# Attention and adjacency stage: gathers of key/value rows signalled per chunk and issued from a GpSimd loop of their own, and a last pair of one tile

A Trainium2 kernel in raw Bass, reviewed for correctness before it was run.

## The reference

~~~python
import numpy as np
import jax
import jax.numpy as jnp
def _softmax(x, axis=-1):
    return jax.nn.softmax(x, axis=axis)
def _gelu(x):
    return jax.nn.gelu(x, approximate=True)
def _silu(x):
    return jax.nn.silu(x)
def _sigmoid(x):
    return jax.nn.sigmoid(x)
def _layernorm(x, axis=-1, eps=1e-05):
    m = jnp.mean(x, axis=axis, keepdims=True)
    v = jnp.var(x, axis=axis, keepdims=True)
    return (x - m) / jnp.sqrt(v + eps)
def _scatter_add(tgt, idx, src, axis=0):
    return tgt.at[idx].add(src)
def _segment_sum(src, seg, n):
    return jax.ops.segment_sum(src, seg, n)
kernel_name = 'mk_gnn_preln_d4_gnn_r16_9e0f8b'
def setup_inputs(seed: int=0):
    np.random.seed(seed)
    _w = jnp.asarray
    def _rec_inputs():
        import jax
        import jax.numpy as jnp
        _gk = jax.random.key(seed)
        x = -0.0001006 + 1 * jax.random.normal(jax.random.fold_in(_gk, 1), (6250, 96), jnp.float32)
        src = jax.random.randint(jax.random.fold_in(_gk, 2), (100000,), 0, 6250, jnp.int32)
        dst = jax.random.randint(jax.random.fold_in(_gk, 3), (100000,), 0, 6250, jnp.int32)
        _o = jnp.argsort(dst, stable=True)
        src = src[_o]
        dst = dst[_o]
        return (x, src, dst)
    x, src, dst = _rec_inputs()
    def _L0_gnn_setup():
        import jax, jax.numpy as jnp
        import numpy as np
        N_NODES = 3125
        N_EDGES = 50000
        D_MODEL = 96
        HEADS = 4
        key = jax.random.key(seed)
        ks = jax.random.split(key, 6)
        scale = 1.0 / np.sqrt(D_MODEL)
        return {'embeds': jax.random.normal(ks[0], (N_NODES, D_MODEL), dtype=jnp.float32), 'qW': jax.random.normal(ks[1], (D_MODEL, D_MODEL), dtype=jnp.float32) * scale, 'kW': jax.random.normal(ks[2], (D_MODEL, D_MODEL), dtype=jnp.float32) * scale, 'vW': jax.random.normal(ks[3], (D_MODEL, D_MODEL), dtype=jnp.float32) * scale, 'rows': jax.random.randint(ks[4], (N_EDGES,), 0, N_NODES, dtype=jnp.int32), 'cols': jax.random.randint(ks[5], (N_EDGES,), 0, N_NODES, dtype=jnp.int32)}
    _L0_gnn_all = _L0_gnn_setup()
    _L0_gnn_in = {k: v for k, v in _L0_gnn_all.items() if k in ('qW', 'kW', 'vW')}
    del _L0_gnn_all
    def _L1_gnn_setup():
        import jax, jax.numpy as jnp
        import numpy as np
        EPS = 1e-07
        BETA = 1.0
        key = jax.random.key(seed)
        k1, k2, k3, k4 = jax.random.split(key, 4)
        N, E, D_IN, D_OUT = (3125, 50000, 96, 96)
        feat = jax.random.normal(k1, (N, D_IN), dtype=jnp.float32)
        src = jax.random.randint(k2, (E,), 0, N, dtype=jnp.int32)
        dst = jax.random.randint(k3, (E,), 0, N, dtype=jnp.int32)
        W = jax.random.normal(k4, (D_IN, D_OUT), dtype=jnp.float32) / np.sqrt(D_IN)
        b = jnp.zeros((D_OUT,), dtype=jnp.float32)
        return {'feat': feat, 'src': src, 'dst': dst, 'W': W, 'b': b}
    _L1_gnn_all = _L1_gnn_setup()
    _L1_gnn_in = {k: v for k, v in _L1_gnn_all.items() if k in ('W', 'b')}
    del _L1_gnn_all
    def _L2_gnn_setup():
        import jax, jax.numpy as jnp
        import numpy as np
        K = 10
        ALPHA = 0.1
        BETA = 0.9
        N_NODES = 3125
        N_EDGES = 50000
        D_FEAT = 96
        key = jax.random.key(seed)
        k1, k2, k3 = jax.random.split(key, 3)
        x = jax.random.normal(k1, (N_NODES, D_FEAT), dtype=jnp.float32)
        row = jax.random.randint(k2, (N_EDGES,), 0, N_NODES, dtype=jnp.int64)
        col = jax.random.randint(k3, (N_EDGES,), 0, N_NODES, dtype=jnp.int64)
        edge_index = jnp.stack([row, col], axis=0)
        return {'x': x, 'edge_index': edge_index}
    _L2_gnn_all = _L2_gnn_setup()
    _L2_gnn_in = {k: v for k, v in _L2_gnn_all.items() if k in ()}
    del _L2_gnn_all
    def _L3_gnn_setup():
        import jax, jax.numpy as jnp
        import numpy as np
        N_NODES = 3125
        N_EDGES = 50000
        IN_DIM = 96
        HID = 96
        def _gcn_conv(x, src, dst, norm, W, b, n_nodes):
            xw = x @ W
            msg = xw[src] * norm[:, None]
            agg = jax.ops.segment_sum(msg, dst, num_segments=n_nodes)
            return agg + b
        key = jax.random.key(seed)
        k1, k2, k3, k4 = jax.random.split(key, 4)
        x = jax.random.normal(k1, (N_NODES, IN_DIM), dtype=jnp.float32)
        edge_index = jax.random.randint(k2, (2, N_EDGES), 0, N_NODES, dtype=jnp.int64)
        s1 = 1.0 / np.sqrt(IN_DIM)
        s2 = 1.0 / np.sqrt(HID)
        W1 = jax.random.normal(k3, (IN_DIM, HID), dtype=jnp.float32) * s1
        b1 = jnp.zeros((HID,), dtype=jnp.float32)
        W2 = jax.random.normal(k4, (HID, HID), dtype=jnp.float32) * s2
        b2 = jnp.zeros((HID,), dtype=jnp.float32)
        return {'x': x, 'edge_index': edge_index, 'W1': W1, 'b1': b1, 'W2': W2, 'b2': b2}
    _L3_gnn_all = _L3_gnn_setup()
    _L3_gnn_in = {k: v for k, v in _L3_gnn_all.items() if k in ('W1', 'b1', 'W2', 'b2')}
    del _L3_gnn_all
    return {'x': x, 'src': src, 'dst': dst, 'L0_gnn_qW': _L0_gnn_in['qW'], 'L0_gnn_kW': _L0_gnn_in['kW'], 'L0_gnn_vW': _L0_gnn_in['vW'], 'L1_gnn_W': _L1_gnn_in['W'], 'L1_gnn_b': _L1_gnn_in['b'], 'L3_gnn_W1': _L3_gnn_in['W1'], 'L3_gnn_b1': _L3_gnn_in['b1'], 'L3_gnn_W2': _L3_gnn_in['W2'], 'L3_gnn_b2': _L3_gnn_in['b2']}
def reference(x, src, dst, L0_gnn_qW, L0_gnn_kW, L0_gnn_vW, L1_gnn_W, L1_gnn_b, L3_gnn_W1, L3_gnn_b1, L3_gnn_W2, L3_gnn_b2):
    import jax
    import jax.numpy as jnp
    def _L0_gnn_ref(embeds, qW, kW, vW, rows, cols):
        import jax, jax.numpy as jnp
        import numpy as np
        N_NODES = 3125
        N_EDGES = 50000
        D_MODEL = 96
        HEADS = 4
        nvar, d = embeds.shape
        dh = d // HEADS
        e = rows.shape[0]
        q = (embeds[rows] @ qW).reshape(e, HEADS, dh)
        k = (embeds[cols] @ kW).reshape(e, HEADS, dh)
        v = (embeds[cols] @ vW).reshape(e, HEADS, dh)
        scores = jnp.clip(jnp.einsum('ehd,ehd->eh', q, k), -10.0, 10.0)
        exp_s = jnp.exp(scores)
        norms = jax.ops.segment_sum(exp_s, rows, num_segments=nvar)[rows]
        w = exp_s / (norms + 1e-08)
        res = jax.ops.segment_sum(w[:, :, None] * v, rows, num_segments=nvar).reshape(nvar, d)
        return embeds + res
    def _L1_gnn_ref(feat, src, dst, W, b):
        import jax, jax.numpy as jnp
        import numpy as np
        EPS = 1e-07
        BETA = 1.0
        N = feat.shape[0]
        m = jax.nn.relu(feat[src]) + EPS
        logits = BETA * m
        seg_max = jax.ops.segment_max(logits, dst, num_segments=N)
        ex = jnp.exp(logits - seg_max[dst])
        denom = jax.ops.segment_sum(ex, dst, num_segments=N)
        a = ex / denom[dst]
        msg = jax.ops.segment_sum(a * m, dst, num_segments=N)
        feats = feat + msg
        return feats @ W + b
    def _L2_gnn_ref(x, edge_index):
        import jax, jax.numpy as jnp
        import numpy as np
        K = 10
        ALPHA = 0.1
        BETA = 0.9
        N_NODES = 3125
        N_EDGES = 50000
        D_FEAT = 96
        n = x.shape[0]
        row, col = (edge_index[0], edge_index[1])
        ones = jnp.ones((edge_index.shape[1],), dtype=x.dtype)
        deg_row = jnp.maximum(jax.ops.segment_sum(ones, row, num_segments=n), 1.0)
        deg_col = jnp.maximum(jax.ops.segment_sum(ones, col, num_segments=n), 1.0)
        w = jax.lax.rsqrt(deg_row[row] * deg_col[col])
        def spmm(feat):
            msg = feat[col] * w[:, None]
            return jax.ops.segment_sum(msg, row, num_segments=n)
        h = x
        out = h
        for _ in range(K):
            out = spmm(out) * BETA + h * ALPHA
        theta = BETA ** K + ALPHA * sum((BETA ** i for i in range(K)))
        return out / jnp.asarray(theta, dtype=x.dtype)
    def _L3_gnn_ref(x, edge_index, W1, b1, W2, b2):
        import jax, jax.numpy as jnp
        import numpy as np
        N_NODES = 3125
        N_EDGES = 50000
        IN_DIM = 96
        HID = 96
        def _gcn_conv(x, src, dst, norm, W, b, n_nodes):
            xw = x @ W
            msg = xw[src] * norm[:, None]
            agg = jax.ops.segment_sum(msg, dst, num_segments=n_nodes)
            return agg + b
        n_nodes = x.shape[0]
        loops = jnp.arange(n_nodes, dtype=edge_index.dtype)
        src = jnp.concatenate([edge_index[0], loops])
        dst = jnp.concatenate([edge_index[1], loops])
        deg = jax.ops.segment_sum(jnp.ones(dst.shape, dtype=x.dtype), dst, num_segments=n_nodes)
        dinv = jnp.where(deg > 0, jax.lax.rsqrt(deg), 0.0)
        norm = dinv[src] * dinv[dst]
        h = jax.nn.relu(_gcn_conv(x, src, dst, norm, W1, b1, n_nodes))
        h = jax.nn.relu(_gcn_conv(h, src, dst, norm, W2, b2, n_nodes))
        return h
    edge_index = jnp.stack([src, dst])
    h = jnp.maximum(_layernorm(x, axis=-1), 0.0)
    x = x + _L0_gnn_ref(h, L0_gnn_qW, L0_gnn_kW, L0_gnn_vW, src, dst)
    h = jnp.maximum(_layernorm(x, axis=-1), 0.0)
    x = x + _L1_gnn_ref(h, src, dst, L1_gnn_W, L1_gnn_b)
    h = jnp.maximum(_layernorm(x, axis=-1), 0.0)
    x = x + _L2_gnn_ref(h, edge_index)
    h = jnp.maximum(_layernorm(x, axis=-1), 0.0)
    x = x + _L3_gnn_ref(h, edge_index, L3_gnn_W1, L3_gnn_b1, L3_gnn_W2, L3_gnn_b2)
    return x
_drawn_inputs = setup_inputs
def setup_inputs(seed=0):
    import zlib
    import numpy as np
    out = dict(_drawn_inputs(seed))
    spreads = {'L1_gnn_b': (0.0, 0.1), 'L3_gnn_b1': (0.0, 0.471), 'L3_gnn_b2': (0.0, 0.396)}
    factors = {}
    for name, (base, spread) in spreads.items():
        noise = np.random.default_rng([zlib.crc32(name.encode()), seed]).standard_normal(out[name].shape)
        drawn = base * np.exp(spread * noise) if base else spread * noise
        out[name] = jnp.asarray(drawn.astype(out[name].dtype))
    for name, factor in factors.items():
        out[name] = (out[name] * factor).astype(out[name].dtype)
    return out
~~~

## The kernel before

This version passed the check below.

Parts that the change does not touch are left out, as marked.

~~~python
from contextlib import ExitStack, contextmanager
import concourse.bass as bass
from concourse import mybir
ALU = mybir.AluOpType
ACT = mybir.ActivationFunctionType
AX = mybir.AxisListType
F32, F16, BF16, F8 = mybir.dt.float32, mybir.dt.float16, mybir.dt.bfloat16, mybir.dt.float8e4
I32, U8 = mybir.dt.int32, mybir.dt.uint8
P = 128
NODES, EDGES, D, HEADS = 6250, 100000, 96, 4
DH = D // HEADS
TILES = -(-NODES // P)
LAST = NODES - (TILES - 1) * P
GROUP = 2 * P
GROUPS = -(-NODES // GROUP)
WIDE = GROUPS * GROUP
PAIRS = (TILES + 1) // 2
BTILES = 2 * PAIRS
RUN = 36
CAP = P * RUN
SCAN = 125
COLS = EDGES // SCAN
CHUNK = 5
CHUNKS = GROUPS // CHUNK
AV = D + HEADS + 1
RING = 7
BODIES = TILES // RING
PANEL = TILES * P
LO = 2048.0
SCALE = 64.0
EXACT = 16.0
EPS_LN, EPS_ATT, EPS_MSG = 1e-5, 1e-8, 1e-7
STEPS, ALPHA, BETA = 10, 0.1, 0.9
THETA = BETA ** STEPS + ALPHA * sum(BETA ** i for i in range(STEPS))
class Sig:
    def __init__(self, ctx, nc, name):
        self.sem = ctx.enter_context(nc.semaphore(name))
        self.count = 0
        self.frames = []
    def now(self, more=0):
        value = self.count + more
        for i, per in self.frames:
            if per:
                value = i * per + value
        return self, value
    def by(self, ins, n=1):
        ins.then_inc(self.sem, n)
        self.count += n
        return self.now()
def wait(eng, *tokens):
    for sig, value in tokens:
        if not isinstance(value, int) or value > 0:
            eng.wait_ge(sig.sem, value)
def settle(eng, spare):
    eng.sem_inc(spare.sem, 1)
class Net:
    def __init__(self, nc, ctx):
        self.nc = nc
        self.v, self.a, self.pe, self.pool, self.sp = nc.vector, nc.scalar, nc.tensor, nc.gpsimd, nc.sync
        self.sigs = []
        def sig(name):
            self.sigs.append((name, Sig(ctx, nc, name)))
            return self.sigs[-1][1]
        self.sv, self.sa, self.se, self.sg = sig("sv"), sig("sa"), sig("se"), sig("sg")
        self.ld = sig("ld")
        self.eg = sig("eg")
        self.kv = [sig("kv0"), sig("kv1")]
        self.row = sig("row")
        self.spare = Sig(ctx, nc, "spare")
        self.used = sig("used")
        self.free = sig("free")
        self.done = sig("done")
        self.ring = [sig(f"ring{r}") for r in range(RING)]
        for s, start in ((self.se, 1), (self.used, RING - 1), (self.free, RING),
                         (self.done, RING)):
            self.pe.sem_inc(s.sem, start)
            s.count = start
    def buf(self, ctx, name, shape, dt):
        return ctx.enter_context(self.nc.sbuf_tensor(name, shape, dt))
    def bank(self, ctx, name, dt=F32):
        return ctx.enter_context(self.nc.psum_tensor(name, [P, 2048 // mybir.dt.size(dt)], dt))
    def V(self, ins):
        return self.sv.by(ins)
    def A(self, ins):
        return self.sa.by(ins)
    def E(self, ins):
        return self.se.by(ins)
    def G(self, ins):
        return self.sg.by(ins)
    def meet(self, *engines):
        own = [(self.v, self.sv), (self.a, self.sa), (self.pe, self.se), (self.pool, self.sg)]
        for e in engines:
            for _, s in own:
                wait(e, s.now())
    @contextmanager
    def loop(self, trips, **per):
        start = {n: s.count for n, s in self.sigs}
        if self.se.frames:
            for e in (self.v, self.a, self.pe, self.pool, self.sp):
                settle(e, self.spare)
        with self.nc.Fori(0, trips) as i:
            for n, s in self.sigs:
                s.frames.append((i, per.get(n, 0)))
            yield i
        found = {n: s.count - start[n] for n, s in self.sigs if s.count != start[n]}
        if found != per:
            raise ValueError(f"increments in one pass: {found}")
        for n, s in self.sigs:
            s.frames.pop()
            s.count = start[n] + trips * per.get(n, 0)
def over(ap, n):
    return ap.unsqueeze(2).to_broadcast([ap.shape[0], ap.shape[1], n])
def under(ap, n):
    return ap.unsqueeze(1).to_broadcast([ap.shape[0], n, ap.shape[1]])
def layernorm_relu(n, s):
    v, a = n.v, n.a
# ... lines 117 to 132 left out
def inv_sqrt(n, y, x, t):
# ... lines 134 to 136 left out
    return n.V(n.v.reciprocal(y[:], y[:]))
def linear(n, s, name, src, w, cols, bias, finish, **per):
    a, pe = n.a, n.pe
    rows_in = D + 1 if bias else D
    n.meet(n.v, a, pe, n.pool)
    with ExitStack() as ctx:
        tr = [n.bank(ctx, f"{name}_tr{i}") for i in range(2)]
        mm = [n.bank(ctx, f"{name}_mm{i}") for i in range(4)]
        def stage(i):
            n.A(a.activation(s.stage[:], src[:, bass.ds(RING * i, RING), :], ACT.Copy))
        def body(i, more):
            wait(pe, n.sa.now(), n.sv.now())
            before = n.se.now()
            moved = []
# ... lines 151 to 159 left out
            for j in range(RING):
# ... lines 161 to 164 left out
                o = mm[j % 4][:, 0:cols]
                t = n.E(pe.matmul(o, s.aT[0:rows_in, j * P:(j + 1) * P], w[0:rows_in, 0:cols], start=True, stop=True))
                ends.append(finish(i, j, o, t))
        stage(0)
        with n.loop(BODIES - 1, **per) as i:
            body(i, True)
        body(BODIES - 1, False)
    n.meet(n.v, a, pe, n.pool)
def load_edges(n, s, src_in, dst_in):
    v, pe, sp = n.v, n.pe, n.sp
    with ExitStack() as ctx:
# ... lines 176 to 178 left out
        first_f = n.buf(ctx, "first_f", [1, GROUPS], F32)
        first = n.buf(ctx, "first", [1, GROUPS], I32)
        pc = n.bank(ctx, "pc")
        sp.dma_start(dall[:], dst_in.rearrange("(p e) -> p e", p=SCAN)).then_inc(n.eg.sem, 16)
        n.eg.count += 16
        wait(v, n.eg.now())
        for g in range(GROUPS):
# ... lines 186 to 188 left out
        wait(pe, t)
        t = n.E(pe.matmul(pc[0:1, 0:GROUPS], s.ones[0:SCAN, 0:1], below[:], start=True, stop=True))
        wait(v, t)
        t = n.V(v.tensor_scalar(first_f[:], pc[0:1, 0:GROUPS], float(EDGES - CAP), None, ALU.min))
        wait(v, t)
        t = n.V(v.tensor_copy(first[:], first_f[:]))
        wait(sp, t)
        for g in range(GROUPS):
            at = sp.value_load(first[0:1, g:g + 1], min_val=0, max_val=EDGES - CAP)
            for buf_, arr in ((s.es, src_in), (s.ed, dst_in)):
                sp.dma_start(buf_[:, g, :], arr[bass.ds(at, CAP)].rearrange("(p r) -> p r", p=P)).then_inc(n.eg.sem, 16)
        n.eg.count += 32 * GROUPS
    return n.eg.now()
def bucket_edges(n, s):
    v, a, pe, pool = n.v, n.a, n.pe, n.pool
    with ExitStack() as ctx:
# ... lines 205 to 220 left out
        t = n.G(pool.iota(base[:], [[GROUP, GROUPS]], base=0, channel_multiplier=0,
                          allow_small_or_imprecise_dtypes=True))
        wait(v, t)
        t = n.V(v.memset(keep[:], 1.0))
# ... lines 225 to 241 left out
        flat = "p k r -> p (k r)"
        def count(g, k):
            of_g = bass.ds(g, 1)
            n.meet(pool)
            wait(v, n.sv.now(), n.sg.now(), n.sa.now(-1))
            t = n.V(v.tensor_tensor(bt[k][:, :, 1:RUN + 1], over(s.count1[:, 0:TILES], RUN),
                                    under(tile1[:, of_g, :].rearrange("p g r -> p (g r)"), TILES), ALU.is_equal))
# ... lines 249 to 258 left out
        def place(g, k, t_vals, t_before, later=1):
            wait(v, t_before, n.sv.now(), n.se.now(-later))
            t = n.V(v.tensor_tensor_scan(seen[:].rearrange(flat), keep[:].rearrange(flat), bt[k][:].rearrange(flat), 0.0,
                                         ALU.mult, ALU.add))
# ... lines 263 to 270 left out
                    wait(pe, t_vals, n.sa.now(-later))
                wait(pe, t)
                te = n.E(pe.matmul(po[:, 0:2 * TILES], onerank[:, r, :], vals[k][:, r, :, :].rearrange("p i k -> p (i k)"),
                                   start=r == 0, stop=r == RUN - 1))
            wait(a, te)
            n.A(a.activation(s.slots[:, :, 0:TILES, bass.ds(g, 1)],
                             po[:, 0:2 * TILES].rearrange("p (i k) -> p i k", i=2).unsqueeze(3), ACT.Copy))
        count(0, 0)
        with n.loop((GROUPS - 1) // 2, sv=2 * (4 + RUN), sg=4, se=2 * (1 + RUN), sa=4) as i:
            was = n.sg.now(), n.sa.now()
            now = count(2 * i + 1, 1)
            place(2 * i, 0, *was)
            count(2 * i + 2, 0)
            place(2 * i + 1, 1, *now)
        place(GROUPS - 1, 0, n.sg.now(), n.sa.now(), later=0)
        n.meet(v, a, pe, pool)
        t = n.V(v.tensor_scalar(base[:], base[:], -1.0, None, ALU.add))
        wait(v, t)
        n.V(v.scalar_tensor_tensor(s.idx[:], s.slots[:, 1, :, :], 1.0,
                                   under(base[:], BTILES), ALU.max, ALU.add))
        t = n.V(v.tensor_scalar(s.slotmax[:], s.slots[:, 0, :, :].rearrange("p k g -> p (k g)"), 0.5, None,
                                ALU.is_gt, ALU.add, accum_out=s.full[:]))
        wait(pe, t)
        t = n.E(pe.matmul(pc[0:1, 0:1], s.ones[:, 0:1], s.full[:], start=True, stop=True))
        wait(v, t)
        n.V(v.tensor_copy(s.filled[:], pc[0:1, 0:1]))
        n.meet(v, a, pe, pool)
def attention_and_adjacency(n, s, ctx):
    nc, v, a, pe, pool, sp = n.nc, n.v, n.a, n.pe, n.pool, n.sp
    CP = 2 * CHUNKS
    UP = GROUPS // 2 + 1
    HOT32 = 5
    class Stage:
        def __init__(self, name, per):
            self.sem, self.per = ctx.enter_context(nc.semaphore(name)), per
            pe.sem_inc(self.sem, per)
        def at(self, pair, e):
            return self, pair * self.per + (e + 1 + self.per)
        def by(self, ins):
            ins.then_inc(self.sem, 1)
    hot, turned, copied, wide = (Stage(f"at_{x}", CP) for x in ("hot", "turned", "copied", "wide"))
    queried, scored, clipped, exped = (Stage(f"at_{x}", CP) for x in ("queried", "scored", "clipped", "exped"))
    weighted, summed = Stage("at_weighted", CP), Stage("at_summed", CP)
    q_in, normed, stored = Stage("at_q_in", 2), Stage("at_normed", 2), Stage("at_stored", 2)
    built_c, built_t, out_c, out_t = (Stage(f"at_{x}", 2 * UP) for x in ("built_c", "built_t", "out_c", "out_t"))
    ix = [n.buf(ctx, f"ix{i}", [P, GROUPS], I32) for i in range(2)]
    sd = [n.buf(ctx, f"sd{i}", [P, 2, GROUPS], F32) for i in range(2)]
    q3 = [n.buf(ctx, f"q3_{i}", [P, 3, D], BF16) for i in range(2)]
    kv = [n.buf(ctx, f"kv_{i}", [P, GROUPS, 2 * D], F32) for i in range(2)]
    row = [n.buf(ctx, f"row_{i}", [P, WIDE], F8) for i in range(2)]
    col = [n.buf(ctx, f"col_{i}", [P, 2 * GROUPS, P], F8) for i in range(2)]
    hs = [n.buf(ctx, f"hs{i}", [P, CHUNK, P], BF16) for i in range(2)]
    hd = [n.buf(ctx, f"hd{i}", [P, CHUNK, GROUP], BF16) for i in range(2)]
    hsT = [n.buf(ctx, f"hsT{i}", [P, CHUNK, P], BF16) for i in range(2)]
    hs32 = [n.buf(ctx, f"hs32_{i}", [P, CHUNK, P], F32) for i in range(HOT32)]
    qk = [n.buf(ctx, f"qk{i}", [P, CHUNK * D], F32) for i in range(2)]
    sc = [n.buf(ctx, f"sc{i}", [P, CHUNK * HEADS], F32) for i in range(2)]
    wv = [n.buf(ctx, f"wv{i}", [P, CHUNK, AV], F32) for i in range(2)]
    rden = [n.buf(ctx, f"rden{i}", [P, HEADS], F32) for i in range(2)]
    most = n.buf(ctx, "most", [P, 2 * UP], F32)
    pt = n.bank(ctx, "pt", BF16)
    pq = [n.bank(ctx, f"pq{i}") for i in range(2)]
    pr = n.bank(ctx, "pr")
    pa = [n.bank(ctx, f"pa{i}") for i in range(4)]
    def gather(X, b):
        wait(pool, weighted.at(X, CHUNKS * (b + 1) - 1 - CP))
        t = n.G(pool.tensor_copy(ix[b][:], s.idx[:, 2 * X + b, :]))
        wait(pool, t)
        settle(pool, n.spare)
        for g in range(GROUPS):
            pool.indirect_dma_start(kv[b][:, g, :], None, s.kv_d, bass.IndirectOffsetOnAxis(
                ap=ix[b][:, g:g + 1], axis=0)).then_inc(n.kv[b].sem, 16)
    def store(X, b):
        for t in (out_c.at(X, UP * (b + 1) - 1), out_t.at(X, UP * (b + 1) - 1)):
            wait(sp, t)
            settle(sp, n.spare)
        sp.dma_start(s.c_d[2 * X + b, :, :], row[b][:].bitcast(U8)).then_inc(n.row.sem, 16)
        sp.dma_start(s.t_d[2 * X + b, :, :], col[b][:].bitcast(U8).rearrange("p m e -> p (m e)")).then_inc(n.row.sem, 16)
        wait(sp, (n.row, X * 64 + 32 * (b + 1)))
        sp.sem_inc(stored.sem, 1)
    def units(e):
        g1 = (e % CHUNKS + 1) * CHUNK
        return [(g // 2 + UP * (e // CHUNKS), g - g % 2, g % 2 + 1)
                for g in range(g1 - CHUNK, g1) if g % 2 == 1 or g == GROUPS - 1]
    def one_hots(X, e):
        b, k, g0 = e // CHUNKS, e % 2, (e % CHUNKS) * CHUNK
        if g0 == 0:
            wait(v, hot.at(X, e - 1))
            t = n.V(v.tensor_copy(sd[b][:], s.slots[:, :, 2 * X + b, :]))
            wait(v, t)
        wait(v, queried.at(X, e - 2), wide.at(X, e - 2))
        for g in range(CHUNK):
            v.tensor_scalar(hs[k][:, g, :], s.count1[:, 0:P], sd[b][:, 0, g0 + g:g0 + g + 1], None, ALU.is_equal)
            t = v.tensor_scalar(hd[k][:, g, :], s.count1[:], sd[b][:, 1, g0 + g:g0 + g + 1], None, ALU.is_equal)
        hot.by(t)
    def turn(X, e):
        wait(pe, hot.at(X, e), copied.at(X, e - 1))
        for g in range(CHUNK):
            t = pe.transpose(pt[:, g * P:(g + 1) * P], hs[e % 2][:, g, :], s.identb[:])
        turned.by(t)
    def copy_turned(X, e):
        wait(a, turned.at(X, e), queried.at(X, e - 2))
        copied.by(a.activation(hsT[e % 2][:].rearrange("p g e -> p (g e)"), pt[:, 0:CHUNK * P], ACT.Copy))
    def copy_wide(X, e):
        wait(a, hot.at(X, e), summed.at(X, e - HOT32))
        wide.by(a.activation(hs32[e % HOT32][:], hs[e % 2][:], ACT.Copy))
    def copy_q(X, b):
        wait(a, queried.at(X, CHUNKS * (b + 1) - 1 - CP))
        q_in.by(a.activation(q3[b][:], s.q3[:, 2 * X + b, :, :], ACT.Copy))
    def query(X, e):
        b, k = e // CHUNKS, e % 2
        wait(pe, copied.at(X, e), scored.at(X, e - 2))
        if e % CHUNKS == 0:
            wait(pe, q_in.at(X, b))
        for g in range(CHUNK):
            for part in range(3):
                t = pe.matmul(pq[k][:, g * D:(g + 1) * D], hsT[k][:, g, :], q3[b][:, part, :],
                              start=part == 0, stop=part == 2)
        queried.by(t)
    def build(X, e):
        k, b, g0 = e % 2, e // CHUNKS, (e % CHUNKS) * CHUNK
        for g in range(CHUNK):
            at = g0 + g
            u, half = at // 2 + UP * b, at % 2
            last = half == 1 or at == GROUPS - 1
            bc, bt = pa[2 * (u % 2)], pa[2 * (u % 2) + 1]
            if half == 0:
                wait(pe, out_c.at(X, u - 2), out_t.at(X, u - 2))
            t = pe.matmul(bc[:, half * GROUP:(half + 1) * GROUP], hs[k][:, g, :], hd[k][:, g, :], start=True, stop=True)
            if last:
                built_c.by(t)
            for m in range(2):
                t = pe.matmul(bt[:, half * GROUP + m * P:half * GROUP + (m + 1) * P],
                              hd[k][:, g, m * P:(m + 1) * P], hs[k][:, g, :], start=True, stop=True)
            if last:
                built_t.by(t)
    def evacuate_c(X, e):
        b = e // CHUNKS
        if e % CHUNKS == 0:
            wait(v, stored.at(X, b - 2))
        for u, g, count in units(e):
            wait(v, built_c.at(X, u), out_c.at(X, u - 1))
            settle(v, n.spare)
            out_c.by(v.tensor_scalar(row[b][:, g * GROUP:(g + count) * GROUP], pa[2 * (u % 2)][:, 0:count * GROUP],
                                     0.0, most[:, u:u + 1], ALU.add, ALU.max, accum_out=most[:, u:u + 1],
                                     saturate=False))
    def evacuate_t(X, e):
        b = e // CHUNKS
        if e % CHUNKS == 0:
            wait(a, stored.at(X, b - 2))
        for u, g, count in units(e):
            wait(a, built_t.at(X, u))
            settle(a, n.spare)
            out_t.by(a.activation(col[b][:, 2 * g:2 * (g + count), :].rearrange("p m e -> p (m e)"),
                                  pa[2 * (u % 2) + 1][:, 0:count * GROUP], ACT.Copy, saturate=False))
    def score(X, e):
        b, k, g0 = e // CHUNKS, e % 2, (e % CHUNKS) * CHUNK
        if g0 == 0:
            wait(v, (n.kv[b], X * (16 * GROUPS) + 16 * GROUPS))
        wait(v, queried.at(X, e), clipped.at(X, e - 2), exped.at(X, e - 2))
        scored.by(v.tensor_tensor(qk[k][:].rearrange("p (g d) -> p g d", d=D),
                                  pq[k][:, 0:CHUNK * D].rearrange("p (g d) -> p g d", d=D),
                                  kv[b][:, g0:g0 + CHUNK, 0:D], ALU.mult))
        wait(v, scored.at(X, e))
        t = n.V(v.tensor_reduce(sc[k][:], qk[k][:].rearrange("p (h d) -> p h d", d=DH), AX.X, ALU.add))
        wait(v, t)
        clipped.by(v.tensor_scalar(sc[k][:], sc[k][:], 10.0, -10.0, ALU.min, ALU.max))
    def exponent(X, e):
        k = e % 2
        wait(a, clipped.at(X, e), summed.at(X, e - 2))
        exped.by(a.activation(wv[k][:, :, D:D + HEADS], sc[k][:].rearrange("p (g h) -> p g h", h=HEADS), ACT.Exp))
    def weigh(X, e):
        b, k, g0 = e // CHUNKS, e % 2, (e % CHUNKS) * CHUNK
        wait(v, exped.at(X, e))
        weighted.by(v.tensor_tensor(
            wv[k][:, :, 0:D].rearrange("p g (h d) -> p g h d", d=DH),
            kv[b][:, g0:g0 + CHUNK, D:2 * D].rearrange("p g (h d) -> p g h d", d=DH),
            wv[k][:, :, D:D + HEADS].unsqueeze(3).to_broadcast([P, CHUNK, HEADS, DH]), ALU.mult))
    def total(X, e):
        b, k, g0 = e // CHUNKS, e % 2, (e % CHUNKS) * CHUNK
        wait(pe, weighted.at(X, e), wide.at(X, e))
        if g0 == 0:
            wait(pe, normed.at(X, b - 1))
        for g in range(CHUNK):
            t = pe.matmul(pr[:, 0:AV], hs32[e % HOT32][:, g, :], wv[k][:, g, :],
                          start=g0 + g == 0, stop=g0 + g == GROUPS - 1)
        summed.by(t)
    def normalize(X, e):
        b = e // CHUNKS
        wait(v, summed.at(X, e), normed.at(X, b - 2))
        t = n.V(v.tensor_scalar(rden[b][:], pr[:, D:D + HEADS], EPS_ATT, None, ALU.add))
        wait(v, t)
        t = n.V(v.reciprocal(rden[b][:], rden[b][:]))
        wait(v, t)
        n.V(v.tensor_tensor(s.R[:, 2 * X + b, :].rearrange("p (h d) -> p h d", d=DH),
                            pr[:, 0:D].rearrange("p (h d) -> p h d", d=DH), over(rden[b][:], DH), ALU.mult))
        wait(v, n.sv.now())
        normed.by(v.tensor_copy(s.odeg[:, bass.ds(2 * X + b, 1)], pr[:, AV - 1:AV]))
    def step(X, c, first=False):
        def behind(stages, lag):
            e = c - lag
            if e < 0 and not first:
                for f in stages:
                    f(X - 1, e + CP)
            elif 0 <= e < CP:
                for f in stages:
                    f(X, e)
        behind([one_hots], 0)
        behind([evacuate_c, evacuate_t], 1)
        if (c - 4) % CP in (CHUNKS - 1, CP - 1):
            behind([normalize], 4)
        if c % CP in (0, CHUNKS - 2) and c < CP:
            copy_q(X, int(c > 0))
        behind([turn, copy_turned], 0)
        behind([query], 1)
        behind([build], 0)
        behind([score, exponent], 2)
        behind([copy_wide], 0)
        behind([weigh, total], 3)
        if c % CHUNKS == 0:
            behind([lambda x, e: store(x, e // CHUNKS)], 1)
    n.meet(v, a, pe, pool)
    for i in range(2):
        n.V(v.memset(wv[i][:, :, AV - 1:AV], 1.0))
    n.V(v.memset(most[:], 0.0))
    n.meet(v, a, pe, pool)
    LAG = 4
    for b in range(2):
        gather(0, b)
    for c in range(LAG):
        step(0, c, first=True)
    with n.loop(PAIRS - 1, sv=18, sg=2) as i:
        for b in range(2):
            gather(i + 1, b)
        for c in range(LAG, CP):
            step(i, c, first=True)
        for c in range(LAG):
            step(i + 1, c)
    for c in range(LAG, CP + LAG):
        step(PAIRS - 1, c, first=True)
    n.row.count += 64 * PAIRS
    for sig in n.kv:
        sig.count += 16 * GROUPS * PAIRS
    n.meet(v, a, pe, pool, sp)
    for e in (v, a, pe, pool, sp):
        wait(e, (n.row, 64 * PAIRS), normed.at(PAIRS - 1, 1), out_t.at(PAIRS - 1, 2 * UP - 1))
    t = n.V(v.tensor_reduce(s.most[:], most[:], AX.X, ALU.max))
    n.meet(v, a, pe, pool, sp)
def aggregate(n, s, ps, panels, U, cols, finish):
    pe, sp = n.pe, n.sp
    mat = s.t_d if panels else s.c_d
    if not panels:
        wait(sp, n.done.now())
    def body(i):
        used0, free0, done0 = n.used.now(), n.free.now(), n.done.now()
        for r in range(RING):
            if panels or r == RING - 1:
                wait(sp, (n.done, done0[1] + (r + 1) - RING))
            else:
                wait(sp, (n.used, used0[1] + (r + 1) - (RING - 1)))
            settle(sp, n.spare)
            slot = s.ring[:, r, :]
            if panels:
                src = mat[RING * i + r, :, 0:PANEL]
                n.ring[r].by(sp.dma_start(slot, src), 16)
            else:
                src = mat[r * RING:(r + 1) * RING, :, bass.ds(i * (RING * P), RING * P)].rearrange("t p e -> p t e")
                n.ring[r].by(sp.dma_start(slot.rearrange("p (t e) -> p t e", t=RING), src), 16)
        w8 = s.ring[:].bitcast(F8)
        if panels:
            for r in range(RING):
                wait(pe, n.ring[r].now(), (n.free, free0[1] + (r + 1) - RING))
                settle(pe, n.spare)
                w = w8[:, r, :].rearrange("p (k e) -> p k e", e=P)
                for k in range(TILES):
                    t = pe.matmul(ps[r][:, 0:cols], w[:, k, :], U[:, k, 0:cols], start=k == 0, stop=k == TILES - 1)
                t = n.done.by(t)
                finish(i, r, ps[r], t)
        else:
            ends = []
            for r in range(RING):
                wait(pe, n.ring[r].now())
                settle(pe, n.spare)
                w = w8[:, r, :].rearrange("p (t j e) -> p t j e", t=RING, j=RING)
                for q in range(RING):
                    for j in range(RING):
                        if r == 0 and q == 0:
                            wait(pe, (n.free, free0[1] + (j + 1) - RING))
                            settle(pe, n.spare)
                        t = pe.matmul(ps[j][:, 0:cols], w[:, q, j, :], U[:, r * RING + q, 0:cols],
                                      start=r == q == 0, stop=r == q == RING - 1)
# ... lines 562 to 577 left out
def softmax_dense(n, s, ps):
    v, a = n.v, n.a
    t_h = layernorm_relu(n, s)
    with ExitStack() as ctx:
        cols = 4 * D + 1
        U = n.buf(ctx, "u1", [P, TILES, cols], F16)
# ... lines 584 to 586 left out
        Y = n.buf(ctx, "y1", [P, TILES, D], F32)
# ... lines 588 to 594 left out
        def finish(i, j, p_, t):
            tile = bass.ds(RING * i + j, 1)
            sums = p_[:, 0:4 * D].rearrange("p (w h d) -> p w h d", w=2, h=2)
            wait(a, t)
# ... lines 599 to 613 left out
        n.meet(v, a, n.pe)
        body = aggregate(n, s, ps, False, U, cols, finish)
        with n.loop(BODIES, used=RING - 1, free=RING, done=RING, sv=7 * RING, sa=RING,
                    **{f"ring{r}": 16 for r in range(RING)}) as i:
            n.meet(v, a)
# ... lines 619 to 643 left out
def appnp_dense(n, s, ps):
# ... lines 645 to 647 left out
    with ExitStack() as ctx:
        Ua = n.buf(ctx, "u2a", [P, TILES, 2 * D], F16)
        Ub = n.buf(ctx, "u2b", [P, TILES, 2 * D], F16)
        UF = n.buf(ctx, "u2f", [P, TILES, D], F32)
# ... lines 652 to 656 left out
        def finish_into(Un):
            def finish(i, j, p_, t):
                tile = bass.ds(RING * i + j, 1)
                wait(a, t)
                t = n.A(a.activation(lo[j][:], p_[:, D:2 * D], ACT.Copy, scale=1.0 / LO))
# ... lines 662 to 674 left out
            return finish
        per = dict(free=RING, done=RING, sv=2 * RING, sa=4 * RING,
                   **{f"ring{r}": 16 for r in range(RING)})
        with n.loop(STEPS // 2, **{k: 2 * BODIES * c for k, c in per.items()}):
            for U, Un in ((Ua, Ub), (Ub, Ua)):
                n.meet(pe)
                body = aggregate(n, s, ps, True, U, 2 * D, finish_into(Un))
                with n.loop(BODIES, **per) as i:
                    n.meet(v, a)
                    body(i)
# ... lines 685 to 695 left out
def gcn_dense(n, s, ps):
# ... lines 697 to 700 left out
    with ExitStack() as ctx:
        U = n.buf(ctx, "u3", [P, TILES, 3 * D], F16)
        UD = n.buf(ctx, "ud3", [P, TILES, D], F32)
# ... lines 704 to 709 left out
        def close(i, j, t, scale):
            tile = bass.ds(RING * i + j, 1)
            wait(v, t)
            t = n.V(v.tensor_tensor(z[j][:], z[j][:], UD[:, tile, :].rearrange("p a d -> p (a d)"), ALU.add))
# ... lines 714 to 721 left out
        n.meet(v, a, pe)
        body = aggregate(n, s, ps, False, U, 2 * D, finish1)
        with n.loop(BODIES, sv=2 * RING, sa=RING, **ring_per) as i:
            n.meet(v, a)
            body(i)
        n.meet(v, a, pe, n.pool)
def gcn_second_dense(n, s, ps):
# ... lines 729 to 731 left out
    with ExitStack() as ctx:
        U = n.buf(ctx, "u4", [P, TILES, 3 * D], BF16)
        UD = n.buf(ctx, "ud4", [P, TILES, D], F32)
# ... lines 735 to 746 left out
        def finish(i, j, p_, t):
            tile = bass.ds(RING * i + j, 1)
            wait(a, t)
            t = n.A(a.activation(lo[j][:], p_[:, 2 * D:3 * D], ACT.Copy))
# ... lines 751 to 758 left out
        n.meet(v, a, pe)
        body = aggregate(n, s, ps, False, U, 3 * D, finish)
        with n.loop(BODIES, sv=3 * RING, sa=RING, **ring_per) as i:
            n.meet(v, a)
            body(i)
# ... lines 764 to 766 left out
def add_to_x(n, s):
    def finish(i, j, p_, t):
        x = s.X[:, bass.ds(RING * i + j, 1), :].rearrange("p a d -> p (a d)")
        wait(n.v, t)
        return n.V(n.v.tensor_tensor(x, p_, x, ALU.add))
    return finish
def relu_to_h(n, s):
    def finish(i, j, p_, t):
        wait(n.a, t)
        return n.A(n.a.activation(s.H[:, bass.ds(RING * i + j, 1), :].rearrange("p a d -> p (a d)"), p_, ACT.Relu))
    return finish
def relu_add_to_x(n, s):
    def finish(i, j, p_, t):
        x = s.X[:, bass.ds(RING * i + j, 1), :].rearrange("p a d -> p (a d)")
        wait(n.v, t)
        return n.V(n.v.scalar_tensor_tensor(x, p_, 0.0, x, ALU.max, ALU.add))
    return finish
def keep_tile(n, into):
    def finish(i, j, p_, t):
        wait(n.v, t)
        return n.V(n.v.tensor_copy(into[:, bass.ds(RING * i + j, 1), :].rearrange("p a d -> p (a d)"), p_))
    return finish
def split_q(n, s, q):
    half = TILES // 2
    parts = [slice(0, half), slice(half, TILES)]
    at = [n.sv.now()] * 2
    for part in range(3):
        for h, tiles in enumerate(parts):
# ... lines 795 to 800 left out
def gnn(nc, x_in, src_in, dst_in, qw, kw, vw, w1, b1, w31, b31, w32, b32, out):
    with ExitStack() as top:
# ... lines 803 to 805 left out
        s.kv_d = nc.dram_tensor("kv_rows", [NODES, 2 * D], F32).ap()
        s.c_d = nc.dram_tensor("adjacency", [BTILES, P, WIDE], U8).ap()
        s.t_d = nc.dram_tensor("adjacency_t", [BTILES, P, WIDE], U8).ap()
# ... lines 809 to 829 left out
        for i, w in enumerate((qw, kw, vw)):
            sp.dma_start(wq[:, i * D:(i + 1) * D], w).then_inc(n.ld.sem, 16)
        for b_, w, bias in zip(wl, (w1, w31, w32), (b1, b31, b32)):
            sp.dma_start(b_[0:D, :], w).then_inc(n.ld.sem, 16)
            sp.dma_start(b_[D:D + 1, :], bias.rearrange("(a n) -> a n", a=1)).then_inc(n.ld.sem, 16)
        sp.dma_start(s.X[:, 0:TILES - 1, :],
                     x_in[0:NODES - LAST, :].rearrange("(k p) f -> p k f", p=P)).then_inc(n.ld.sem, 16)
        wait(sp, t)
        sp.dma_start(s.X[0:LAST, TILES - 1, :], x_in[NODES - LAST:NODES, :]).then_inc(n.ld.sem, 16)
        n.ld.count += 16 * 11
        t_loaded = n.ld.now()
        n.G(pool.memset(s.ones[:], 1.0))
        n.G(pool.memset(s.ident[:], 0.0))
        t = n.G(pool.iota(s.count1[:], [[1, GROUP]], base=1, channel_multiplier=0,
                          allow_small_or_imprecise_dtypes=True))
        wait(pool, t)
        n.G(pool.affine_select(out=s.ident[:], in_=s.ident[:], compare_op=ALU.not_equal, fill=1.0, base=0,
# ... lines 847 to 854 left out
        with ExitStack() as ctx:
# ... lines 856 to 859 left out
            with ExitStack() as c2:
# ... lines 861 to 869 left out
                with ExitStack() as c3:
                    qkv = n.buf(c3, "qkv", [P, TILES, 3 * D], F32)
                    linear(n, s, "qkv", s.H, wq, 3 * D, False, keep_tile(n, qkv), sv=RING, sa=3, se=2 * RING)
                    wait(sp, n.sv.now())
                    sp.dma_start(s.kv_d[0:NODES - LAST, :].rearrange("(k p) f -> p k f", p=P),
                                 qkv[:, 0:TILES - 1, D:3 * D]).then_inc(n.ld.sem, 16)
                    sp.dma_start(s.kv_d[NODES - LAST:NODES, :], qkv[0:LAST, TILES - 1, D:3 * D]).then_inc(n.ld.sem, 16)
                    n.ld.count += 32
                    split_q(n, s, qkv[:, :, 0:D])
# ... lines 879 to 883 left out
        with ExitStack() as ctx:
            pf = n.bank(ctx, "pf")
            high = n.buf(ctx, "high", [1, 1], F32)
            wait(pe, n.sv.now())
            t = n.E(pe.matmul(pf[0:1, 0:P], s.most[:], s.ident[:], start=True, stop=True))
            wait(v, t)
# ... lines 890 to 911 left out
def store_x(n, s, out):
    wait(n.sp, n.sv.now())
    n.sp.dma_start(out[0:NODES - LAST, :].rearrange("(k p) f -> p k f", p=P),
                   s.X[:, 0:TILES - 1, :]).then_inc(n.ld.sem, 16)
    n.sp.dma_start(out[NODES - LAST:NODES, :], s.X[0:LAST, TILES - 1, :]).then_inc(n.ld.sem, 16)
    n.ld.count += 32
    wait(n.sp, n.ld.now())
# ... lines 919 to 936 left out
class Edges:
    def __init__(self, n, s, ctx, src_in, dst_in):
# ... lines 939 to 950 left out
        self.m_d = n.nc.dram_tensor("e_pairs", [TILES * P, 2 * D + 1], F32).ap()
        self.u_d = n.nc.dram_tensor("e_rows", [TILES * P, D], F32).ap()
        for b, arr in ((self.src, src_in), (self.dst, dst_in)):
            n.sp.dma_start(b[:], arr.rearrange("(p e) -> p e", p=SCAN)).then_inc(n.ld.sem, 16)
        n.ld.count += 32
        n.V(n.v.tensor_scalar(self.count0[:], s.count1[0:SCAN, 0:P], 1.0, None, ALU.subtract))
        wait(n.v, n.ld.now())
        wait(n.pool, n.ld.now())
    def publish(self, table, rows):
        n = self.n
        n.meet(n.sp)
        n.sp.dma_start(table.rearrange("(k p) f -> p k f", p=P), rows).then_inc(n.ld.sem, 16)
        n.ld.count += 16
        for e in (n.v, n.a, n.pool):
            wait(e, n.ld.now())
    def sum(self, loads, key, width, message=None, **per):
        n, s = self.n, self.s
        v, a, pe, pool = n.v, n.a, n.pe, n.pool
# ... lines 969 to 973 left out
        with n.loop(COLS, **{k: c for k, c in per.items() if c}) as e:
# ... lines 975 to 981 left out
            n.V(v.tensor_copy(self.rel[:], key[:, bass.ds(e, 1)]))
            wait(v, n.kv[0].now())
            wait(a, n.kv[0].now())
            wait(pe, n.kv[0].now())
            if message is not None:
                message()
# ... lines 988 to 998 left out
def edge_layers(n, s, wq, wl, src_in, dst_in, out):
    v, a, nc = n.v, n.a, n.nc
    with ExitStack() as ctx:
# ... lines 1002 to 1006 left out
        q_d = nc.dram_tensor("e_qkv", [TILES * P, 3 * D], F32).ap()
        n.meet(n.sp)
        n.sp.dma_start(q_d.rearrange("(k p) f -> p k f", p=P), qkv[:]).then_inc(n.ld.sem, 16)
        n.ld.count += 16
        for e in (v, a, n.sp, n.pool):
            wait(e, n.ld.now())
    with ExitStack() as ctx:
        E = Edges(n, s, ctx, src_in, dst_in)
# ... lines 1015 to 1086 left out
_INS = ["x", "src", "dst", "L0_gnn_qW", "L0_gnn_kW", "L0_gnn_vW", "L1_gnn_W", "L1_gnn_b",
        "L3_gnn_W1", "L3_gnn_b1", "L3_gnn_W2", "L3_gnn_b2"]
_OUTS = [((NODES, D), "float32")]
def kernel(**inputs):
# ... lines 1091 to 1095 left out
    for name in _INS:
        arr = np.ascontiguousarray(inputs[name])
        arrays[f"in_{name}_dram"] = arr
        args.append(nc.dram_tensor(f"in_{name}_dram", arr.shape, mybir.dt.from_np(arr.dtype), kind="ExternalInput").ap())
    for i, (shape, dtype) in enumerate(_OUTS):
        args.append(nc.dram_tensor(f"out_{i}_dram", shape, mybir.dt.from_np(np.dtype(dtype)), kind="ExternalOutput").ap())
# ... lines 1102 to 1105 left out
~~~

## The change

The gathers of key and value rows no longer wait for a whole tile. Each chunk of five groups has its own DMA semaphore, so a chunk of `kv[b]` is refilled once its previous contents have been weighed, and `score` starts when its own chunk has landed. GpSimd issues all gathers from a loop of its own, ahead of the main pipeline and held back only by semaphores. Since 49 tiles make 24 full pairs and one half, the last pair runs a single tile and the padding tile is dropped.

~~~diff
--- before.py
+++ after.py
@@ -300,17 +300,21 @@
     CP = 2 * CHUNKS
     UP = GROUPS // 2 + 1
     HOT32 = 5
     class Stage:
-        def __init__(self, name, per):
+        def __init__(self, name, per, primed=True):
             self.sem, self.per = ctx.enter_context(nc.semaphore(name)), per
-            pe.sem_inc(self.sem, per)
+            self.start = per if primed else 0
+            if primed:
+                pe.sem_inc(self.sem, per)
         def at(self, pair, e):
-            return self, pair * self.per + (e + 1 + self.per)
+            return self, pair * self.per + (e + 1 + self.start)
         def by(self, ins):
             ins.then_inc(self.sem, 1)
     hot, turned, copied, wide = (Stage(f"at_{x}", CP) for x in ("hot", "turned", "copied", "wide"))
     queried, scored, clipped, exped = (Stage(f"at_{x}", CP) for x in ("queried", "scored", "clipped", "exped"))
+    gathered = [Stage(f"at_kv{e}", 16 * CHUNK, primed=False) for e in range(CP)]
+    indexed = Stage("at_ix", 2)
     weighted, summed = Stage("at_weighted", CP), Stage("at_summed", CP)
     q_in, normed, stored = Stage("at_q_in", 2), Stage("at_normed", 2), Stage("at_stored", 2)
     built_c, built_t, out_c, out_t = (Stage(f"at_{x}", 2 * UP) for x in ("built_c", "built_t", "out_c", "out_t"))
     ix = [n.buf(ctx, f"ix{i}", [P, GROUPS], I32) for i in range(2)]
@@ -332,15 +336,19 @@
     pq = [n.bank(ctx, f"pq{i}") for i in range(2)]
     pr = n.bank(ctx, "pr")
     pa = [n.bank(ctx, f"pa{i}") for i in range(4)]
     def gather(X, b):
-        wait(pool, weighted.at(X, CHUNKS * (b + 1) - 1 - CP))
-        t = n.G(pool.tensor_copy(ix[b][:], s.idx[:, 2 * X + b, :]))
-        wait(pool, t)
-        settle(pool, n.spare)
-        for g in range(GROUPS):
-            pool.indirect_dma_start(kv[b][:, g, :], None, s.kv_d, bass.IndirectOffsetOnAxis(
-                ap=ix[b][:, g:g + 1], axis=0)).then_inc(n.kv[b].sem, 16)
+        for e in range(b * CHUNKS, (b + 1) * CHUNKS):
+            wait(pool, weighted.at(X, e - CP))
+            if e == b * CHUNKS:
+                wait(pool, *(gathered[x].at(X, -1) for x in range(e, e + CHUNKS)))
+                wait(pool, indexed.at(X, b - 1))
+                indexed.by(pool.tensor_copy(ix[b][:], s.idx[:, 2 * X + b, :]))
+                wait(pool, indexed.at(X, b))
+            settle(pool, n.spare)
+            for g in range(e % CHUNKS * CHUNK, (e % CHUNKS + 1) * CHUNK):
+                pool.indirect_dma_start(kv[b][:, g, :], None, s.kv_d, bass.IndirectOffsetOnAxis(
+                    ap=ix[b][:, g:g + 1], axis=0)).then_inc(gathered[e].sem, 16)
     def store(X, b):
         for t in (out_c.at(X, UP * (b + 1) - 1), out_t.at(X, UP * (b + 1) - 1)):
             wait(sp, t)
             settle(sp, n.spare)
@@ -424,10 +432,9 @@
             out_t.by(a.activation(col[b][:, 2 * g:2 * (g + count), :].rearrange("p m e -> p (m e)"),
                                   pa[2 * (u % 2) + 1][:, 0:count * GROUP], ACT.Copy, saturate=False))
     def score(X, e):
         b, k, g0 = e // CHUNKS, e % 2, (e % CHUNKS) * CHUNK
-        if g0 == 0:
-            wait(v, (n.kv[b], X * (16 * GROUPS) + 16 * GROUPS))
+        wait(v, gathered[e].at(X, 16 * CHUNK - 1))
         wait(v, queried.at(X, e), clipped.at(X, e - 2), exped.at(X, e - 2))
         scored.by(v.tensor_tensor(qk[k][:].rearrange("p (g d) -> p g d", d=D),
                                   pq[k][:, 0:CHUNK * D].rearrange("p (g d) -> p g d", d=D),
                                   kv[b][:, g0:g0 + CHUNK, 0:D], ALU.mult))
@@ -465,22 +472,22 @@
         n.V(v.tensor_tensor(s.R[:, 2 * X + b, :].rearrange("p (h d) -> p h d", d=DH),
                             pr[:, 0:D].rearrange("p (h d) -> p h d", d=DH), over(rden[b][:], DH), ALU.mult))
         wait(v, n.sv.now())
         normed.by(v.tensor_copy(s.odeg[:, bass.ds(2 * X + b, 1)], pr[:, AV - 1:AV]))
-    def step(X, c, first=False):
+    def step(X, c, first=False, chunks=CP):
         def behind(stages, lag):
             e = c - lag
             if e < 0 and not first:
                 for f in stages:
                     f(X - 1, e + CP)
-            elif 0 <= e < CP:
+            elif 0 <= e < chunks:
                 for f in stages:
                     f(X, e)
         behind([one_hots], 0)
         behind([evacuate_c, evacuate_t], 1)
         if (c - 4) % CP in (CHUNKS - 1, CP - 1):
             behind([normalize], 4)
-        if c % CP in (0, CHUNKS - 2) and c < CP:
+        if c % CP in (0, CHUNKS - 2) and c < chunks - 1:
             copy_q(X, int(c > 0))
         behind([turn, copy_turned], 0)
         behind([query], 1)
         behind([build], 0)
@@ -494,27 +501,29 @@
         n.V(v.memset(wv[i][:, :, AV - 1:AV], 1.0))
     n.V(v.memset(most[:], 0.0))
     n.meet(v, a, pe, pool)
     LAG = 4
+    last_tiles = TILES - 2 * (PAIRS - 1)
     for b in range(2):
         gather(0, b)
+    with pool.Fori(1, PAIRS - 1) as X:
+        for b in range(2):
+            gather(X, b)
+    for b in range(last_tiles):
+        gather(PAIRS - 1, b)
     for c in range(LAG):
         step(0, c, first=True)
-    with n.loop(PAIRS - 1, sv=18, sg=2) as i:
-        for b in range(2):
-            gather(i + 1, b)
+    with n.loop(PAIRS - 1, sv=18) as i:
         for c in range(LAG, CP):
             step(i, c, first=True)
         for c in range(LAG):
             step(i + 1, c)
-    for c in range(LAG, CP + LAG):
-        step(PAIRS - 1, c, first=True)
-    n.row.count += 64 * PAIRS
-    for sig in n.kv:
-        sig.count += 16 * GROUPS * PAIRS
+    for c in range(LAG, last_tiles * CHUNKS + LAG):
+        step(PAIRS - 1, c, first=True, chunks=last_tiles * CHUNKS)
+    n.row.count += 32 * TILES
     n.meet(v, a, pe, pool, sp)
     for e in (v, a, pe, pool, sp):
-        wait(e, (n.row, 64 * PAIRS), normed.at(PAIRS - 1, 1), out_t.at(PAIRS - 1, 2 * UP - 1))
+        wait(e, n.row.now(), normed.at(PAIRS - 1, last_tiles - 1), out_t.at(PAIRS - 1, last_tiles * UP - 1))
     t = n.V(v.tensor_reduce(s.most[:], most[:], AX.X, ALU.max))
     n.meet(v, a, pe, pool, sp)
 def aggregate(n, s, ps, panels, U, cols, finish):
     pe, sp = n.pe, n.sp
~~~

## The check

The check is the build for the chip, then a run in the instruction-level simulator with its race detector on. The run must end, and the outputs must be finite and agree with the reference within bounds. The ways it can end:

A. it passes
B. a data race: two accesses to the same memory (SBUF, PSUM or DRAM) that nothing orders, a PSUM bank conflict among them
C. a semaphore race: a wait that different increments can meet, or an increment or clear that is not ordered with a wait and can change what the wait sees
D. deadlock or hang: instructions wait on each other for ever, whether the build finds the cycle, the simulator stops, or the run times out
E. NaN or inf turns up in an output or on the way
F. wrong values: finite, but they differ from the reference by more than the check allows
G. a read of memory that was never written or still holds another tile's data, or an access out of bounds
H. the build refuses the kernel: no space, an operand or instruction that the hardware rules do not allow, or a check of the builder such as low-precision accumulation
I. the chip stops the program with an error

## The review, before the run

The numbers: TILES 49, PAIRS 25, GROUPS 25, CHUNKS 5, CP 10, UP 13, `last_tiles` 1.

**kv reuse.** GpSimd's DMAs write `kv[b]`; V reads it in `score` and `weigh`.
- `wait(pool, weighted.at(X, e - CP))` asks for 10X+e+1. With the prime of 10, that is exactly what V has posted after weighing chunk e of pair X-1.
- V has already waited on `scored` by then, so both reads are finished. Chunks occupy disjoint group ranges.

**gathered.**
- It is unprimed, and five DMAs of 16 give 80 per pair. V waits for 80X+80.
- The next five on that semaphore are issued only after V has weighed chunk e, which follows V's wait. No later increment can meet an earlier wait.
- Only full totals are awaited, so the order in which the DMAs complete does not matter.
- At X=0, `at(0, -1)` is 0 and `wait` skips it.

**ix reuse.** In-flight indirect DMAs read `ix[b]`. Before the copy, GpSimd waits for all five `gathered[x].at(X, -1)`, so every descriptor of the previous pair is done. The new copy is awaited through `indexed.at(X, b)` before the DMAs.

**indexed.** It is primed with 2. The waits run 2, 3 for (0,0), then 3, 4 for (0,1), then 4, 5 for (1,0). The wait before each increment also orders it behind the prime.

**Deadlock.**
- V's `score(X, e)` needs a gather that depends on `weigh(X-1, e)`, which is earlier in V's stream.
- GpSimd reaches `n.loop` only after its own loop, while the other engines already run there. This is safe if `nc.Fori` has no barrier across engines. The semaphore thresholds written as `i * per`, with no reset, and the run-ahead in `aggregate` suggest that it has none.
- GpSimd's empty body in the main loop has precedent in other loops.

**Loop accounting.** V posts 2 (`sd`) + 10 (`tensor_reduce`) + 6 (`normalize`) = 18 on sv. Nothing posts sg any more, which agrees with `n.loop(PAIRS - 1, sv=18)`. GpSimd's trips are X=0, 1..23 and 24, so 24·80=1920 is what `gather(24, 0)` awaits.

**Short tail.**
- c runs over 4..8 with `chunks=5`. Chunk 4 is built at 4, queried and evacuated at 5, scored at 6, weighed at 7 and normalized at 8. `store(24, 0)` falls at c=5.
- `copy_q(24, 1)` still runs at c=3 inside the loop. It reads the padding of `s.q3` as before, and its result goes unused. Later ACT work posts `out_t`, which every engine awaits.

**Final waits.**
- row: 32·49=1568, equal to 24·64+32.
- normed: 48+1+2=51, equal to 2+49.
- out_t: 24·26+13+26=663, equal to 26+24·26+13.
- V has consumed every gather before the last `normed`, so they are ordered.
- `n.kv` is neither counted nor incremented here, so later users start consistently from zero.

**Resources.** SBUF and PSUM are unchanged.

**Numerics.** The arithmetic on the 49 real tiles is unchanged.

**Least trust: the dropped tile 49.** Adjacency row 49, `s.R[:, 49]` and `s.odeg[:, 49]` are no longer written.
- `aggregate` reads only tiles 0..48 of both matrices: `mat[RING * i + r, ...]` and `mat[r * RING:(r + 1) * RING, ...]`.
- `s.R` must be cut to 49 tiles to match X.
- `s.odeg` must have at least 50 columns, and its consumer is in left-out lines. `inv_sqrt` works on whole tensors (`y[:]`). A consumer working on 49-tile data would slice first, which is the likelier form.

A smaller doubt is the engine-level `pool.Fori`, which no other visible code uses.

Chances: A 0.68, B 0.04, C 0.04, D 0.05, E 0.05, F 0.02, G 0.06, H 0.05, I 0.01.

Forecast: A.

## The result

The version passed the check.

## An earlier try

An earlier version of this change failed with a data race:

~~~text
RaceCondition: Single-core race (core 0)
WRITE(ix0) without proper synchronization with prior op READ(ix0) that updates at_kv2 to 16, but this WRITE only waited on at_kv2 >= 0.
Prior Instruction I-1787 :  PL DMACopy out=[dt.float32@kv_0_set+1920:[[4800, 128], [1, 192]]] in=[dt.float32@kv_rows_set:[[192, 6250], [1, 192]], dt.int32@ix0_set+10:[[25, 128], [1, 1]], R[Pool_last_index_1785]] queue=qPoolDynamic mode=Copy oob_is_err=True cce_op=AluOpType.bypass single_packet=False ant_dge_precooked=False  update:S[at_kv2]+=16
Current Instruction I-2297 :  PL TensorCopy out=[dt.int32@ix0_set:[[25, 128], [1, 25]]] in=[dt.int32@idx_set:R[Pool_tmp_2304][[1250, 128], [1, 25]]]  update:S[sg]++1
~~~

From that version to this one:

~~~diff
--- before.py
+++ after.py
@@ -295,28 +295,31 @@
         wait(v, t)
         n.V(v.tensor_copy(s.filled[:], pc[0:1, 0:1]))
         n.meet(v, a, pe, pool)
 def attention_and_adjacency(n, s, ctx):
     nc, v, a, pe, pool, sp = n.nc, n.v, n.a, n.pe, n.pool, n.sp
     CP = 2 * CHUNKS
     UP = GROUPS // 2 + 1
     HOT32 = 5
     class Stage:
-        def __init__(self, name, per):
+        def __init__(self, name, per, primed=True):
             self.sem, self.per = ctx.enter_context(nc.semaphore(name)), per
-            pe.sem_inc(self.sem, per)
+            self.start = per if primed else 0
+            if primed:
+                pe.sem_inc(self.sem, per)
         def at(self, pair, e):
-            return self, pair * self.per + (e + 1 + self.per)
+            return self, pair * self.per + (e + 1 + self.start)
         def by(self, ins):
             ins.then_inc(self.sem, 1)
     hot, turned, copied, wide = (Stage(f"at_{x}", CP) for x in ("hot", "turned", "copied", "wide"))
     queried, scored, clipped, exped = (Stage(f"at_{x}", CP) for x in ("queried", "scored", "clipped", "exped"))
-    gathered = [ctx.enter_context(nc.semaphore(f"at_kv{e}")) for e in range(CP)]
+    gathered = [Stage(f"at_kv{e}", 16 * CHUNK, primed=False) for e in range(CP)]
+    indexed = Stage("at_ix", 2)
     weighted, summed = Stage("at_weighted", CP), Stage("at_summed", CP)
     q_in, normed, stored = Stage("at_q_in", 2), Stage("at_normed", 2), Stage("at_stored", 2)
     built_c, built_t, out_c, out_t = (Stage(f"at_{x}", 2 * UP) for x in ("built_c", "built_t", "out_c", "out_t"))
     ix = [n.buf(ctx, f"ix{i}", [P, GROUPS], I32) for i in range(2)]
     sd = [n.buf(ctx, f"sd{i}", [P, 2, GROUPS], F32) for i in range(2)]
     q3 = [n.buf(ctx, f"q3_{i}", [P, 3, D], BF16) for i in range(2)]
     kv = [n.buf(ctx, f"kv_{i}", [P, GROUPS, 2 * D], F32) for i in range(2)]
     row = [n.buf(ctx, f"row_{i}", [P, WIDE], F8) for i in range(2)]
     col = [n.buf(ctx, f"col_{i}", [P, 2 * GROUPS, P], F8) for i in range(2)]
@@ -331,25 +334,26 @@
     most = n.buf(ctx, "most", [P, 2 * UP], F32)
     pt = n.bank(ctx, "pt", BF16)
     pq = [n.bank(ctx, f"pq{i}") for i in range(2)]
     pr = n.bank(ctx, "pr")
     pa = [n.bank(ctx, f"pa{i}") for i in range(4)]
     def gather(X, b):
         for e in range(b * CHUNKS, (b + 1) * CHUNKS):
             wait(pool, weighted.at(X, e - CP))
             if e == b * CHUNKS:
-                wait(pool, n.sg.now())
-                t = n.G(pool.tensor_copy(ix[b][:], s.idx[:, 2 * X + b, :]))
-                wait(pool, t)
+                wait(pool, *(gathered[x].at(X, -1) for x in range(e, e + CHUNKS)))
+                wait(pool, indexed.at(X, b - 1))
+                indexed.by(pool.tensor_copy(ix[b][:], s.idx[:, 2 * X + b, :]))
+                wait(pool, indexed.at(X, b))
             settle(pool, n.spare)
             for g in range(e % CHUNKS * CHUNK, (e % CHUNKS + 1) * CHUNK):
                 pool.indirect_dma_start(kv[b][:, g, :], None, s.kv_d, bass.IndirectOffsetOnAxis(
-                    ap=ix[b][:, g:g + 1], axis=0)).then_inc(gathered[e], 16)
+                    ap=ix[b][:, g:g + 1], axis=0)).then_inc(gathered[e].sem, 16)
     def store(X, b):
         for t in (out_c.at(X, UP * (b + 1) - 1), out_t.at(X, UP * (b + 1) - 1)):
             wait(sp, t)
             settle(sp, n.spare)
         sp.dma_start(s.c_d[2 * X + b, :, :], row[b][:].bitcast(U8)).then_inc(n.row.sem, 16)
         sp.dma_start(s.t_d[2 * X + b, :, :], col[b][:].bitcast(U8).rearrange("p m e -> p (m e)")).then_inc(n.row.sem, 16)
         wait(sp, (n.row, X * 64 + 32 * (b + 1)))
         sp.sem_inc(stored.sem, 1)
     def units(e):
@@ -423,19 +427,19 @@
         if e % CHUNKS == 0:
             wait(a, stored.at(X, b - 2))
         for u, g, count in units(e):
             wait(a, built_t.at(X, u))
             settle(a, n.spare)
             out_t.by(a.activation(col[b][:, 2 * g:2 * (g + count), :].rearrange("p m e -> p (m e)"),
                                   pa[2 * (u % 2) + 1][:, 0:count * GROUP], ACT.Copy, saturate=False))
     def score(X, e):
         b, k, g0 = e // CHUNKS, e % 2, (e % CHUNKS) * CHUNK
-        v.wait_ge(gathered[e], X * (16 * CHUNK) + 16 * CHUNK)
+        wait(v, gathered[e].at(X, 16 * CHUNK - 1))
         wait(v, queried.at(X, e), clipped.at(X, e - 2), exped.at(X, e - 2))
         scored.by(v.tensor_tensor(qk[k][:].rearrange("p (g d) -> p g d", d=D),
                                   pq[k][:, 0:CHUNK * D].rearrange("p (g d) -> p g d", d=D),
                                   kv[b][:, g0:g0 + CHUNK, 0:D], ALU.mult))
         wait(v, scored.at(X, e))
         t = n.V(v.tensor_reduce(sc[k][:], qk[k][:].rearrange("p (h d) -> p h d", d=DH), AX.X, ALU.add))
         wait(v, t)
         clipped.by(v.tensor_scalar(sc[k][:], sc[k][:], 10.0, -10.0, ALU.min, ALU.max))
     def exponent(X, e):
@@ -493,30 +497,32 @@
         if c % CHUNKS == 0:
             behind([lambda x, e: store(x, e // CHUNKS)], 1)
     n.meet(v, a, pe, pool)
     for i in range(2):
         n.V(v.memset(wv[i][:, :, AV - 1:AV], 1.0))
     n.V(v.memset(most[:], 0.0))
     n.meet(v, a, pe, pool)
     LAG = 4
     last_tiles = TILES - 2 * (PAIRS - 1)
-    gather(0, 0)
+    for b in range(2):
+        gather(0, b)
+    with pool.Fori(1, PAIRS - 1) as X:
+        for b in range(2):
+            gather(X, b)
+    for b in range(last_tiles):
+        gather(PAIRS - 1, b)
     for c in range(LAG):
         step(0, c, first=True)
-    with n.loop(PAIRS - 1, sv=18, sg=2) as i:
-        gather(i, 1)
-        gather(i + 1, 0)
+    with n.loop(PAIRS - 1, sv=18) as i:
         for c in range(LAG, CP):
             step(i, c, first=True)
         for c in range(LAG):
             step(i + 1, c)
-    if last_tiles == 2:
-        gather(PAIRS - 1, 1)
     for c in range(LAG, last_tiles * CHUNKS + LAG):
         step(PAIRS - 1, c, first=True, chunks=last_tiles * CHUNKS)
     n.row.count += 32 * TILES
     n.meet(v, a, pe, pool, sp)
     for e in (v, a, pe, pool, sp):
         wait(e, n.row.now(), normed.at(PAIRS - 1, last_tiles - 1), out_t.at(PAIRS - 1, last_tiles * UP - 1))
     t = n.V(v.tensor_reduce(s.most[:], most[:], AX.X, ALU.max))
     n.meet(v, a, pe, pool, sp)
 def aggregate(n, s, ps, panels, U, cols, finish):
~~~

## Which parts matter

Each of these was run through the same check:

- the change without its part at lines 428 to 429 (from `if g0 == 0:`) of the kernel before: deadlocked ("DeadlockException: Deadlock detected! / simulate(): machine quiescent with 5 timeline(s) still parked — deadlock: /   core 0 I-1934: parked on SemWait { wait: SyncWait { sync_type: semaphore, id: 139, ant_name: Some("at_weighted"), wait_mode: sem_ge_reg, wait_value: None, wait_reg: Some("Pool_tmp_1930") }, receive_overhead_ns: 8 }")

## Why

The riskiest place is the reuse of `ix[b]`, because in-flight indirect DMAs read it. An earlier try decides this point. In its `gather`, the gates just before the copy were `wait(pool, weighted.at(X, e - CP))` for the tile's first chunk and `wait(pool, n.sg.now())`.

The first gate proves that V weighed the tile's first chunk. By then V has also passed the gather wait of the second, since `step` calls `score` at lag 2 before `weigh` at lag 3, so two chunks' DMAs are done. Those of chunks 2 to 4, counted from 0, may still be reading indices. The detector named such a read: the DMA writes `kv_0_set+1920`, which is 10 groups of 192 columns. Group 10 is the first of chunk 2, and it updates `at_kv2`. The later write of `ix0` "only waited on at_kv2 >= 0".

The kernel before did not have this hole. It waited for the tile's last chunk to be weighed, and V had waited for the whole tile of kv before that.

The present version waits for all five chunks: `wait(pool, *(gathered[x].at(X, -1) for x in range(e, e + CHUNKS)))`. The value is 80X, the full total of pairs 0 to X-1. The new copy is awaited through `indexed.at(X, b)` before any DMA uses it.

`kv[b]` is ordered per chunk. `weighted.at(X, e - CP)` is 10X+e+1, which is the prime of 10 plus V's posts through chunk e of pair X-1. V waits for `gathered[e].at(X, 16 * CHUNK - 1)`, which is 80X+80. The next five DMAs on that semaphore are issued only after V has passed that wait. A count of 80X+80 therefore needs all five completions, in whatever order they land.

One run restored the old wait in `score`. In code order, Pool's loop `with pool.Fori(1, PAIRS - 1) as X` comes first. Its first wait on `weighted` is at X=1, e=0, and asks for 11 where the prime gives 10. Later in the code come V's `score(0, 0)` at c=2 and `weigh(0, 0)` at c=3.

With the old lines V stops in `score(0, 0)` for `n.kv[0]` to reach 400, and no gather increments that semaphore any more. So Pool waits for V's `weigh`, and V waits for a count that nobody posts. The printed line shows Pool parked on `at_weighted`. V's stop follows from the code.

Pool runs a loop of its own before joining `n.loop`, and `gather(24, 0)` needs pair 23 weighed inside that joint loop. A barrier across engines at entry to `nc.Fori` would have hung the kernel. The pass shows that no such barrier held the simulated run.

The change from `n.G` to `indexed` matters too. `pool.Fori` pushes no frame, so `n.sg.now()` inside it would be the same number on every trip. Leaving the copy on `sg` was not run.

The totals for 49 tiles agree: row 32·49 = 24·64+32 = 1568, `normed` 48+1+2 = 51, `out_t` 624+13+26 = 663. The old values for 50 tiles would ask for 1600 and 52, which nobody posts; not run.

The pass shows that no bad value from column 49 of `s.odeg` or tile 49 of `s.R`, which this stage no longer writes, disturbed the checked run. It does not show whether left-out lines slice them or fill them first. No run separates the prime wait `indexed.at(X, b - 1)` from the rest, and none shows a gain in time.

## On a chip

The GPSIMD Engine Reference of the Trainium skill says that consecutive Pool instructions do not order the eight Q7 cores, and the code has a semaphore wait between the copy into `ix[b]` and the DMAs that read it. Whether the Pool queue holds up with many indirect DMAs outstanding, and whether the gathers really overlap better, is left to a chip run; nothing shown measures either.

## The review in hindsight

The forecast was right. The deciding step is the paragraph on `ix` reuse: "GpSimd waits for all five `gathered[x].at(X, -1)`, so every descriptor of the previous pair is done." That is exactly the order the earlier try lacked, and the race report on `ix0` confirms that it is needed.

The deadlock paragraph also traced the right chain, from Pool's wait on `weighted` back to V's earlier work. The run with the old wait restored broke that chain by leaving V without a producer.

Two points were closed by inference. One is that `nc.Fori` has no barrier, argued from the rest of the code. The other is that the consumer of `s.odeg` slices before use, judged "the likelier form". Both were marked as such. The pass settles the first for the simulator and shows the second harmless in the checked run. No real flaw stands out.

## What to carry to other kernels

When a wait is split into finer chunks, list every buffer the old coarse wait protected, the index tile read by in-flight indirect DMAs included. The consumer's signal for one chunk does not prove that every later chunk's DMAs are complete, so order the rewrite of a buffer shared by all chunks behind every chunk's full count, as the waits here do. When a producer moves to a new semaphore, move every consumer's wait with it, since a wait left on the old one can stop the engine and those that wait on it.
